# A change to a kernel

A Trainium2 kernel in raw Bass. Each change is traced through the code before it is run; then its result is given, and at the end why.

## The reference

~~~python
import numpy as np
import jax
import jax.numpy as jnp
def _softmax(x, axis=-1):
    return jax.nn.softmax(x, axis=axis)
def _gelu(x):
    return jax.nn.gelu(x, approximate=True)
def _silu(x):
    return jax.nn.silu(x)
def _sigmoid(x):
    return jax.nn.sigmoid(x)
def _layernorm(x, axis=-1, eps=1e-05):
    m = jnp.mean(x, axis=axis, keepdims=True)
    v = jnp.var(x, axis=axis, keepdims=True)
    return (x - m) / jnp.sqrt(v + eps)
def _scatter_add(tgt, idx, src, axis=0):
    return tgt.at[idx].add(src)
def _segment_sum(src, seg, n):
    return jax.ops.segment_sum(src, seg, n)
kernel_name = 'mk_adj_resnorm_d1_adj_r2_d9d0b1'
def setup_inputs(seed: int=0):
    np.random.seed(seed)
    _w = jnp.asarray
    def _rec_inputs():
        import jax
        import jax.numpy as jnp
        _gk = jax.random.key(seed)
        x = -0.0005207 + 1.001 * jax.random.normal(jax.random.fold_in(_gk, 1), (8192, 128), jnp.float32)
        _a = jax.random.bernoulli(jax.random.fold_in(_gk, 2), 0.000488281, (8192, 8192))
        _a = jnp.logical_or(_a, jnp.swapaxes(_a, -1, -2))
        _a = jnp.logical_or(_a, jnp.eye(8192, dtype=bool))
        _af = _a.astype(jnp.float32)
        adj = _af
        return (x, adj)
    x, adj = _rec_inputs()
    def _L0_gnn_setup():
        import jax, jax.numpy as jnp
        import numpy as np
        NEG_INF = -9000000000000000.0
        NEG_SLOPE = 0.2
        key = jax.random.key(seed)
        k1, k2, k3, k4 = jax.random.split(key, 4)
        N, d_in, d_out = (4096, 128, 128)
        x = jax.random.normal(k1, (N, d_in), dtype=jnp.float32)
        adj = jax.random.randint(k2, (N, N), 0, 2).astype(jnp.float32)
        W = jax.random.normal(k3, (d_in, d_out), dtype=jnp.float32) * (1.0 / np.sqrt(d_in))
        a = jax.random.normal(k4, (2 * d_out,), dtype=jnp.float32) * (1.0 / np.sqrt(2 * d_out))
        return {'x': x, 'adj': adj, 'W': W, 'a': a}
    _L0_gnn_all = _L0_gnn_setup()
    _L0_gnn_in = {k: v for k, v in _L0_gnn_all.items() if k in ('W', 'a')}
    del _L0_gnn_all
    return {'x': x, 'adj': adj, 'L0_gnn_W': _L0_gnn_in['W'], 'L0_gnn_a': _L0_gnn_in['a']}
def reference(x, adj, L0_gnn_W, L0_gnn_a):
    import jax
    import jax.numpy as jnp
    def _L0_gnn_ref(x, adj, W, a):
        import jax, jax.numpy as jnp
        import numpy as np
        NEG_INF = -9000000000000000.0
        NEG_SLOPE = 0.2
        d_out = W.shape[1]
        Wh = x @ W
        e_src = Wh @ a[:d_out]
        e_dst = Wh @ a[d_out:]
        e = jax.nn.leaky_relu(e_src[:, None] + e_dst[None, :], NEG_SLOPE)
        N = Wh.shape[0]
        mask = (adj > 0) | jnp.eye(N, dtype=bool)
        e = jnp.where(mask, e, NEG_INF)
        alpha = jax.nn.softmax(e, axis=1)
        h = alpha @ Wh
        return h
    x = _layernorm(x + _L0_gnn_ref(x, adj, L0_gnn_W, L0_gnn_a), axis=-1)
    return x
_drawn_inputs = setup_inputs
def setup_inputs(seed=0):
    import zlib
    import numpy as np
    out = dict(_drawn_inputs(seed))
    spreads = {}
    factors = {}
    for name, (base, spread) in spreads.items():
        noise = np.random.default_rng([zlib.crc32(name.encode()), seed]).standard_normal(out[name].shape)
        drawn = base * np.exp(spread * noise) if base else spread * noise
        out[name] = jnp.asarray(drawn.astype(out[name].dtype))
    for name, factor in factors.items():
        out[name] = (out[name] * factor).astype(out[name].dtype)
    return out
~~~

## The kernel

This version passes the check below. Parts that the changes do not touch are left out, as marked.

~~~python
import concourse.bass as bass
from concourse import mybir
from contextlib import ExitStack
def gat_resnorm_kernel(nc: bass.Bass, x_dram: bass.AP, adj_dram: bass.AP, w_dram: bass.AP, a_dram: bass.AP,
# ... lines 5 to 10 stand in the diff
    AX = mybir.AxisListType
    P = 128
    N, D = x_dram.shape
    SLOPE = 0.2
# ... lines 15 to 55 stand in the diff
        x_sb = sb("x_sb", [P, NG, G, D], fp32)
        xt = sb("xt", [P, XT, GR], fp32)
        w_ext = sb("w_ext", [P, D + 2], fp32)
        wt = sb("wt", [P, D], fp32)
        a_sb = sb("a_sb", [P, 2], fp32)
        ident = sb("ident", [P, P], fp32)
        st = sb("st", [P, 2, RT], fp32)
        tmax_p = sb("tmax_p", [P, 1], fp32)
        tneg_p = sb("tneg_p", [P, 1], fp32)
        tneg = sb("tneg", [P, 1], fp32)
        wide = sb("wide", [P, 1], i32)
        above = sb("above", [P, RT], fp32)
        den = sb("den", [P, G], fp32)
        tmax = sb("tmax", [P, 1], fp32)
        shift8 = sb("shift8", [P, 1], fp32)
        shift2 = sb("shift2", [P, 1], fp32)
        q = sb("q", [P, RT], fp32)
# ... lines 73 to 79 stand in the diff
        rden = sb("rden", [P, G], fp32)
        y = sb("y", [P, G, D], fp32)
        stats = sb("stats", [P, G, 6], fp32)
        mv = sb("mv", [P, G, 2], fp32)
        eps_sb = sb("eps_sb", [P, 1], fp32)
# ... lines 85 to 92 stand in the diff
        w_max = sb("w_max", [P, 3], fp32)
        w_exp = sb("w_exp", [P, 1], fp32)
        w_add = sb("w_add", [P, 1], fp32)
        w_den = sb("w_den", [P, 3], fp32)
        w_px = sb("w_px", [P, D], fp32)
        w_pxt = sb("w_pxt", [P, D], fp32)
        w_y = sb("w_y", [P, D], fp32)
        w_o = sb("w_o", [P, D], fp32)
        w_mean = sb("w_mean", [P, 2], fp32)
        w_sq = sb("w_sq", [P, D], fp32)
        w_var = sb("w_var", [P, 1], fp32)
        w_std = sb("w_std", [P, 2], fp32)
        tr = [ctx.enter_context(nc.psum_tensor(f"tr{k}", [P, 512], fp32)) for k in range(TR)]
# ... lines 106 to 114 stand in the diff
        diag_in = sem("diag_in")
        adj_in = [sem(f"adj_in{k}") for k in range(AR)]
        zeroed = sem("zeroed")
        ident_ready = sem("ident_ready")
        consts_ready = sem("consts_ready")
        wt_psum = sem("wt_psum")
        wt_ready = sem("wt_ready")
        wa_psum = sem("wa_psum")
        wext_ready = sem("wext_ready")
        xt_psum = sem("xt_psum")
        xt_ready = sem("xt_ready")
        wh_psum = sem("wh_psum")
        st_ready = sem("st_ready")
        tmaxp_ready = sem("tmaxp_ready")
        tmax_ready = sem("tmax_ready")
        shift_ready = sem("shift_ready")
        v_ready = sem("v_ready")
        q_ready = sem("q_ready")
        above_ready = sem("above_ready")
        rhocol_ready = sem("rhocol_ready")
        tneg_step = sem("tneg_step")
        tnegp_ready = sem("tnegp_ready")
        tneg_ready = sem("tneg_ready")
        wide_ready = sem("wide_ready")
        self_step = sem("self_step")
        ones_ready = sem("ones_ready")
        whv_ready = sem("whv_ready")
        rho_psum = sem("rho_psum")
        rho_ready = sem("rho_ready")
        rho_t_psum = sem("rho_t_psum")
        rho_rows_ready = sem("rho_rows_ready")
# ... lines 146 to 152 stand in the diff
        acc_taken = sem("acc_taken")
        den_ready = sem("den_ready")
        rden_ready = sem("rden_ready")
        y_ready = sem("y_ready")
        stats_ready = sem("stats_ready")
        var_ready = sem("var_ready")
        std_ready = sem("std_ready")
        rstd_ready = sem("rstd_ready")
        o_ready = sem("o_ready")
        o_out = sem("o_out")
        w_tnext_ready = sem("w_tnext_ready")
        w_spread = sem("w_spread")
        w_trow_ready = sem("w_trow_ready")
        w_free = sem("w_free")
        w_in_adj = sem("w_in_adj")
        w_own = sem("w_own")
        w_scores = sem("w_scores")
        w_nums = sem("w_nums")
        w_tr = sem("w_tr")
        w_copied = sem("w_copied")
        w_mult = sem("w_mult")
        w_px_ready = sem("w_px_ready")
        w_pxt_psum = sem("w_pxt_psum")
        w_pxt_ready = sem("w_pxt_ready")
        w_h = sem("w_h")
        w_var_ready = sem("w_var_ready")
        w_std_ready = sem("w_std_ready")
        w_o_ready = sem("w_o_ready")
        w_out = sem("w_out")
# ... lines 182 to 225 stand in the diff
            pool.wait_ge(zeroed, 1)
# ... lines 227 to 236 stand in the diff
            pool.wait_ge(acc_taken, FIRST)
            pool.wait_ge(ones_ready, 1)
            pool.wait_ge(v_ready, 1)
            for k in range(0, RT, VC):
                piece = whv[:, k:k + VC, 0:DE]
                nc.gpsimd.tensor_tensor(piece, piece, v[:, k:k + VC].unsqueeze(2).broadcast_to([P, VC, DE]),
                                        ALU.mult).then_inc(whv_ready, 1)
            pool.wait_ge(tnegp_ready, 1)
            nc.gpsimd.partition_all_reduce(tneg[:, :], tneg_p[:, :], P,
                                           bass.bass_isa.ReduceOp.max).then_inc(tneg_ready, 1)
        @block.scalar
        def _(act):
            act.dma_start(w_ext[:, 0:D], w_dram).then_inc(w_in, 16)
            with nc.allow_non_contiguous_dma(reason="a_src and a_dst as columns"):
                act.dma_start(a_sb[:, :], a_dram.rearrange("(k p) -> p k", p=P)).then_inc(a_in, 16)
            def copy_xt(g):
                act.wait_ge(xt_psum, g + 1)
                if g >= XT:
                    act.wait_ge(wh_psum, (g - XT + 1) * (G // WB))
# ... lines 256 to 272 stand in the diff
            act.wait_ge(shift_ready, 1)
            act.wait_ge(st_ready, 1)
            act.wait_ge(above_ready, 1)
            nc.scalar.activation(rho_col[:, 0:RT], above[:, :], ACT.Exp, scale=-(1.0 - SLOPE)).then_inc(rhocol_ready, 1)
            nc.scalar.activation(v[:, :], st[:, 1, :], ACT.Exp, bias=shift2[:, :], scale=SLOPE).then_inc(v_ready, 1)
            nc.scalar.activation(q[:, :], st[:, 1, :], ACT.Exp, bias=shift8[:, :],
# ... lines 279 to 288 stand in the diff
            act.wait_ge(wide_ready, 1)
            is_wide = act.value_load(wide[0:1, 0:1], min_val=0, max_val=1)
            with act.If(is_wide > 0):
                with act.Fori(0, RT) as r:
                    act.wait_ge(w_scores, r + 1)
                    nc.scalar.activation(e_row, e_row, ACT.Exp, bias=w_max[:, 2:3], accum_out=w_den[:, 0:1])
                    nc.scalar.activation(w_exp[:, :], w_self[:, 1:2], ACT.Exp, bias=w_max[:, 2:3]).then_inc(w_nums, 1)
                    for k in range(RT):
                        act.wait_ge(w_tr, r * RT + (k + 1))
                        if k >= PR:
                            act.wait_ge(w_mult, r * RT + (k - PR + 1))
                        nc.scalar.copy(pt[:, k % PR, 0:P], tr[k % TR][:, 0:P]).then_inc(w_copied, 1)
                    act.wait_ge(w_pxt_psum, r + 1)
                    nc.scalar.copy(w_pxt[:, :], tr[0][:, 0:P]).then_inc(w_pxt_ready, 1)
                    act.wait_ge(w_var_ready, r + 1)
                    nc.scalar.activation(w_std[:, 0:1], w_var[:, :], ACT.Sqrt, scale=1.0 / D,
                                         bias=eps_sb[:, :]).then_inc(w_std_ready, 1)
        @block.vector
        def _(dve):
            nc.vector.memset(rho_col[:, RT:P], 0.0)
            nc.vector.memset(eps_sb[:, :], EPS).then_inc(consts_ready, 1)
            dve.wait_ge(wt_psum, 1)
            nc.vector.tensor_copy(wt[:, :], rho_ps[:, 0:D]).then_inc(wt_ready, 1)
            dve.wait_ge(w_in, 16)
            dve.wait_ge(wa_psum, 1)
            nc.vector.tensor_copy(w_ext[:, D:D + 2], acc[0][:, 0:2]).then_inc(wext_ready, 1)
            with dve.Fori(0, FIRST // G) as b:
                for k in range(G):
                    dve.wait_ge(wh_psum, b * G + (k + 1))
                    nc.vector.tensor_copy(whv[:, bass.ds(b * (G * WB) + k * WB, WB), :],
                                          acc_wh[k]).then_inc(acc_taken, 1)
            dve.wait_ge(acc_taken, FIRST)
            nc.vector.reduce_max(tmax_p[:, :], whv[:, :, D + 1], AX.X).then_inc(tmaxp_ready, 1)
            nc.vector.tensor_copy(st[:, :, :], whv[:, :, D:D + 2].rearrange("p t k -> p k t")).then_inc(st_ready, 1)
            dve.wait_ge(st_ready, 1)
            nc.vector.memset(whv[:, :, D:D + 1], 1.0).then_inc(ones_ready, 1)
            dve.wait_ge(tmax_ready, 1)
            nc.vector.tensor_scalar(shift8[:, :], tmax[:, :], -(1.0 - SLOPE), None, ALU.mult)
            nc.vector.tensor_scalar(shift2[:, :], tmax[:, :], -SLOPE, None, ALU.mult).then_inc(shift_ready, 1)
            nc.vector.tensor_scalar(above[:, :], st[:, 0, :], tmax[:, :], 0.0, ALU.add, ALU.max).then_inc(above_ready, 1)
# ... lines 329 to 347 stand in the diff
                    dve.wait_ge(acc_ready, g * G)
                elif not first:
# ... lines 350 to 356 stand in the diff
                    nc.vector.scalar_tensor_tensor(
                        out=num[:, a, :], in0=whv[:, bass.ds(g * G + a, 1), 0:DE].rearrange("p t d -> p (t d)"),
                        scalar=self_num[:, bass.ds(g * G + a, 1)], in1=acc[a][:, 0:DE],
                        op0=ALU.mult, op1=ALU.add).then_inc(acc_taken, 1)
            def invert_denominators(g):
                dve.wait_ge(acc_taken, g * G + (FIRST + G))
                nc.vector.tensor_scalar(den[:, :], num[:, :, D], TINY, None, ALU.max).then_inc(den_ready, 1)
                dve.wait_ge(den_ready, g + 1)
                nc.vector.reciprocal(rden[:, :], den[:, :]).then_inc(rden_ready, 1)
            def add_residual(g):
                dve.wait_ge(rden_ready, g + 1)
                for a in range(G):
                    nc.vector.scalar_tensor_tensor(out=y[:, a, :], in0=num[:, a, 0:D], scalar=rden[:, a:a + 1],
                                                   in1=x_sb[:, bass.ds(g, 1), a, :].rearrange("p g d -> p (g d)"),
                                                   op0=ALU.mult, op1=ALU.add).then_inc(y_ready, 1)
            def row_stats(g):
                for a in range(G):
                    dve.wait_ge(y_ready, g * G + (a + 1))
                    last = nc.vector.bn_stats(stats[:, a, :], y[:, a, :])
                last.then_inc(stats_ready, 1)
            def row_variances():
                for a in range(G):
                    last = nc.vector.bn_aggr(mv[:, a, :], stats[:, a, :])
                last.then_inc(var_ready, 1)
            def invert_std(g):
                dve.wait_ge(std_ready, g + 1)
                nc.vector.reciprocal(rstd[:, :], std[:, :]).then_inc(rstd_ready, 1)
            def normalise(g):
# ... lines 385 to 400 stand in the diff
            nc.vector.tensor_copy(rho_rows[:, :], rho_t_ps[0:RT, 0:P]).then_inc(rho_rows_ready, 1)
            self_loops()
            span_of_t()
            with dve.Fori(1, NP) as p:
                pair(0, p, False)
# ... lines 406 to 413 stand in the diff
                    numerators(g, 0, k, False)
                    if k == 1:
                        take_sums(g - 1)
                    elif k == 3:
                        invert_denominators(g - 1)
                    elif k == 4:
                        add_residual(g - 1)
                    elif k == 6:
                        row_stats(g - 1)
                    elif k == 8:
                        row_variances()
                    elif k == PAIR - 2:
# ... lines 426 to 433 stand in the diff
            row_stats(NG - 1)
            dve.wait_ge(stats_ready, NG)
            row_variances()
            invert_std(NG - 1)
            normalise(NG - 1)
            def wide_tile(r):
                own = [0]
                def tied(instruction, least):
# ... lines 442 to 451 stand in the diff
                tied(nc.vector.tensor_tensor(w_t[:, 1:2], w_t[:, 0:1], t_i, ALU.max), base)
                tied(nc.vector.tensor_tensor(w_max[:, 0:1], w_t[:, 1:2], s_i, ALU.add), base)
                tied(nc.vector.scalar_tensor_tensor(out=w_max[:, 1:2], in0=w_max[:, 0:1], scalar=SLOPE,
                                                    in1=w_max[:, 0:1], op0=ALU.mult, op1=ALU.max), base)
                tied(nc.vector.tensor_scalar(w_max[:, 2:3], w_max[:, 1:2], -1.0, None, ALU.mult), base)
                tied(nc.vector.tensor_tensor(w_self[:, 0:1], s_i, t_i, ALU.add), base)
                tied(nc.vector.scalar_tensor_tensor(out=w_self[:, 1:2], in0=w_self[:, 0:1], scalar=SLOPE,
                                                    in1=w_self[:, 0:1], op0=ALU.mult, op1=ALU.max), base)
                tied(nc.vector.tensor_scalar(e_row, e_row, s_i, None, ALU.add), base)
                nc.vector.scalar_tensor_tensor(out=e_row, in0=e_row, scalar=SLOPE, in1=e_row,
                                               op0=ALU.mult, op1=ALU.max).then_inc(w_scores, 1)
                dve.wait_ge(w_nums, r + 1)
                tied(nc.vector.scalar_tensor_tensor(out=w_add[:, :], in0=adj_ii, scalar=0.0, in1=w_exp[:, :],
                                                    op0=ALU.is_le, op1=ALU.mult), base)
                tied(nc.vector.tensor_tensor(w_den[:, 1:2], w_den[:, 0:1], w_add[:, :], ALU.add), base)
                tied(nc.vector.reciprocal(w_den[:, 2:3], w_den[:, 1:2]), base)
                dve.wait_ge(w_mult, r * RT + RT)
                nc.vector.scalar_tensor_tensor(out=w_px[:, :], in0=x_i, scalar=w_add[:, :], in1=acc[0][:, 0:D],
                                               op0=ALU.mult, op1=ALU.add).then_inc(w_px_ready, 1)
                dve.wait_ge(w_h, r + 1)
                tied(nc.vector.scalar_tensor_tensor(out=w_y[:, :], in0=acc[1][:, 0:D], scalar=w_den[:, 2:3], in1=x_i,
                                                    op0=ALU.mult, op1=ALU.add), base)
                tied(nc.vector.reduce_sum(w_mean[:, 0:1], w_y[:, :], AX.X), base)
                tied(nc.vector.tensor_scalar(w_mean[:, 1:2], w_mean[:, 0:1], 1.0 / D, None, ALU.mult), base)
                tied(nc.vector.tensor_scalar(w_y[:, :], w_y[:, :], w_mean[:, 1:2], None, ALU.subtract), base)
                tied(nc.vector.tensor_tensor(w_sq[:, :], w_y[:, :], w_y[:, :], ALU.mult), base)
                nc.vector.reduce_sum(w_var[:, :], w_sq[:, :], AX.X).then_inc(w_var_ready, 1)
# ... lines 479 to 499 stand in the diff
        @block.tensor
        def _(pe):
            pe.wait_ge(ident_ready, 1)
            pe.wait_ge(w_in, 16)
            nc.tensor.transpose(rho_ps[:, 0:D], w_ext[:, 0:D], ident[:, :]).then_inc(wt_psum, 1)
            def transpose_x(g):
                if g in X_PIECES:
                    pe.wait_ge(x_in[X_PIECES.index(g)], 16)
                if g >= TR:
                    pe.wait_ge(xt_ready, g - TR + 1)
                for a in range(G):
                    last = nc.tensor.transpose(tr[g % TR][:, a * P:(a + 1) * P], x_sb[:, g, a, :], ident[:, :])
                last.then_inc(xt_psum, 1)
            def project_x(g):
                pe.wait_ge(xt_ready, g + 1)
                for a in range(G):
                    k = (g * G + a) // WB
                    if k >= G and a % WB == 0:
                        pe.wait_ge(acc_taken, k - G + 1)
                    last = nc.tensor.matmul(acc_wh[k % G][:, a % WB, :], xt[:, g % XT, a * P:(a + 1) * P],
                                            w_ext[:, :], start=True, stop=True)
                    if a % WB == WB - 1:
                        last.then_inc(wh_psum, 1)
            transpose_x(0)
            pe.wait_ge(wt_ready, 1)
            pe.wait_ge(a_in, 16)
            nc.tensor.matmul(acc[0][:, 0:2], wt[:, :], a_sb[:, :], start=True, stop=True).then_inc(wa_psum, 1)
            pe.wait_ge(wext_ready, 1)
            for g in range(NG):
# ... lines 529 to 565 stand in the diff
                                           rho_col[:, a:a + 1].broadcast_to([P, P]), ident[:, :])
# ... lines 567 to 581 stand in the diff
                with pe.Fori(0, NG) as c:
                    pe.wait_ge(w_tnext_ready, c + 1)
                    for a in range(G):
# ... lines 585 to 598 stand in the diff
                            nc.tensor.matmul(acc[0][:, 0:D], pt[:, (k - 1) % PR, 0:P],
                                             x_sb[:, (k - 1) // G, (k - 1) % G, :],
                                             start=k == 1, stop=k == RT).then_inc(w_mult, 1)
                    pe.wait_ge(w_px_ready, r + 1)
                    nc.tensor.transpose(tr[0][:, 0:P], w_px[:, :], ident[:, :]).then_inc(w_pxt_psum, 1)
                    pe.wait_ge(w_pxt_ready, r + 1)
                    nc.tensor.matmul(acc[1][:, 0:D], w_pxt[:, :], w_ext[:, 0:D], start=True, stop=True).then_inc(w_h, 1)
_INS = ["x", "adj", "L0_gnn_W", "L0_gnn_a"]
_OUTS = [((8192, 128), "float32")]
def kernel(**inputs):
    import numpy as _np
    import concourse.bacc as _bacc
    from concourse import mybir as _mybir
    from concourse.bass_utils import run_bass_kernel_spmd as _run
    nc = _bacc.Bacc("TRN2", target_bir_lowering=False, num_devices=1)
    arrays, args = {}, []
    for name in _INS:
        a = _np.ascontiguousarray(inputs[name])
        arrays[f"in_{name}_dram"] = a
        args.append(nc.dram_tensor(f"in_{name}_dram", a.shape, _mybir.dt.from_np(a.dtype), kind="ExternalInput").ap())
    for i, (shape, dtype) in enumerate(_OUTS):
        dt = _mybir.dt.from_np(_np.dtype(dtype))
        args.append(nc.dram_tensor(f"out_{i}_dram", shape, dt, kind="ExternalOutput").ap())
# ... lines 622 to 624 left out
~~~

## The check

Each version is built for the chip and then run in the instruction-level simulator with its race detector on. The run must end, and the outputs must be finite and agree with the reference within bounds. A version can fail by a data race, a semaphore race, a deadlock, NaN or inf, wrong values, a read of memory that it has not written, or a refusal by the build. The simulator fills memory that was never written with NaN and refuses most reads of bytes that still belong to an earlier tile.

## Change 1, to the kernel above

~~~diff
--- before.py
+++ after.py
@@ -5,6 +5,7 @@
                        out_dram: bass.AP):
     fp32 = mybir.dt.float32
     i32 = mybir.dt.int32
+    u32 = mybir.dt.uint32
     u8 = mybir.dt.uint8
     ALU = mybir.AluOpType
     ACT = mybir.ActivationFunctionType
@@ -15,41 +16,50 @@
     EPS = 1e-5
     RT = N // P
     G = 4
+    Q = 4
+    S = P // Q
     GR = G * P
     NG = RT // G
-    CH = 1024
+    H = 2
+    CH = Q * G * H * S
+    CQ = CH // Q
     CT = CH // P
     NC = N // CH
     PAIR = 2 * CT
     NP = NC // 2
     AR = 4
-    MR = 2
-    PK = 4
+    WORDS = GR
+    WG = NC * H
+    MR = 4
+    MT = 2
     TR = 2
     PR = 4
-    LEAD = TR - 1
-    BC = CT // PK
     XT = 4
     WB = 2
     FIRST = RT // WB
     X_PIECES = [0, 1, 2, 4, 8, NG]
     DE = D + 1
-    VC = 8
+    VC = 4
     RANGE = 40.0
     TINY = 1e-30
     LOW = -1e30
     MASK_SCALE = 2.0 ** -23
-    x_tiles = x_dram.rearrange("(g p a) d -> p g a d", p=P, a=G)
-    out_tiles = out_dram.rearrange("(g p a) d -> p g a d", p=P, a=G)
-    adj_tiles = adj_dram.rearrange("(g p a) j -> p g a j", p=P, a=G)
+    nodes = dict(b=Q, a=G, h=H, r=S)
+    x_rows = x_dram.rearrange("(n b a h r) d -> r n b h a d", **nodes)
+    out_rows = out_dram.rearrange("(n b a h r) d -> r n b h a d", **nodes)
+    adj_rows = adj_dram.rearrange("(n b a h r) j -> r n h (b a) j", **nodes)
+    adj_tile_rows = adj_dram.rearrange("(n b a h r) j -> r n b h a j", **nodes)
+    def quadrant(b):
+        return slice(b * S, (b + 1) * S)
     ctx = ExitStack()
     with ctx:
         def sb(name, shape, dt):
             return ctx.enter_context(nc.sbuf_tensor(name, shape, dt))
         def sem(name):
             return ctx.enter_context(nc.semaphore(name))
-        adj_sb = sb("adj_sb", [P, AR, G, CH], fp32)
-        mask_sb = sb("mask_sb", [P, MR, G, CH], u8)
+        adj_sb = sb("adj_sb", [P, AR, Q * G, CQ], fp32)
+        mask_sb = sb("mask_sb", [P, MR, WORDS * G], u8)
+        mask_t = sb("mask_t", [P, MT, WORDS], u32)
         rho = sb("rho", [P, N], fp32)
         whv = sb("whv", [P, RT, D + 2], fp32)
         pt = sb("pt", [P, PR, GR], fp32)
@@ -73,7 +83,7 @@
         v = sb("v", [P, RT], fp32)
         rho_col = sb("rho_col", [P, P], fp32)
         rho_rows = sb("rho_rows", [RT, P], fp32)
-        diag = sb("diag", [P, NG, G, 1], fp32)
+        diag = sb("diag", [P, RT], fp32)
         top = sb("top", [P, RT], fp32)
         self_num = sb("self_num", [P, RT], fp32)
         num = sb("num", [P, G, DE], fp32)
@@ -85,8 +95,8 @@
         std = sb("std", [P, G], fp32)
         rstd = sb("rstd", [P, G], fp32)
         o_sb = sb("o_sb", [P, G, D], fp32)
-        e_row = adj_sb[:, 0:2, :, :].rearrange("p s g c -> p (s g c)")
-        t_row = adj_sb[:, 2:4, :, :].rearrange("p s g c -> p (s g c)")
+        e_row = adj_sb[:, 0:2, :, :].rearrange("p s m c -> p (s m c)")
+        t_row = adj_sb[:, 2:4, :, :].rearrange("p s m c -> p (s m c)")
         t_next = sb("t_next", [P, G], fp32)
         w_t = sb("w_t", [P, 2], fp32)
         w_self = sb("w_self", [P, 2], fp32)
@@ -106,9 +116,10 @@
         acc = [ctx.enter_context(nc.psum_tensor(f"acc{a}", [P, 512], fp32)) for a in range(G)]
         rho_ps = ctx.enter_context(nc.psum_tensor("rho_ps", [P, 512], fp32))
         rho_t_ps = ctx.enter_context(nc.psum_tensor("rho_t_ps", [P, 512], fp32))
-        rho_dram = nc.dram_tensor("rho_rows_dram", (RT, P), fp32, kind="Internal").ap()
+        rho_dram = nc.dram_tensor("rho_dram", (NG, Q, G, S), fp32, kind="Internal").ap()
         acc_wh = [t[:, :].rearrange("p (w c) -> p w c", w=WB)[:, :, 0:D + 2] for t in acc]
-        tr_mask = [[t[:, :].bitcast(u8).rearrange("p (i h) -> p i h", h=PK)[:, :, h] for h in range(PK)] for t in tr]
+        mask_bytes = [mask_t[:, k, :].bitcast(u8).rearrange("p (i a) -> p i a", a=G) for k in range(MT)]
+        pt_tiles = [pt[:, k, :].rearrange("p (b a r) -> p a b r", b=Q, a=G) for k in range(PR)]
         x_in = [sem(f"x_in{k}") for k in range(len(X_PIECES) - 1)]
         w_in = sem("w_in")
         a_in = sem("a_in")
@@ -146,7 +157,7 @@
         rho_out = sem("rho_out")
         rho_in = sem("rho_in")
         mask_ready = sem("mask_ready")
-        tr_ready = sem("tr_ready")
+        mask_t_ready = sem("mask_t_ready")
         pt_ready = sem("pt_ready")
         pt_used = sem("pt_used")
         acc_ready = sem("acc_ready")
@@ -182,44 +193,66 @@
         block = ctx.enter_context(nc.Block())
         @block.sync
         def _(sp):
-            def load_adj(g, c):
-                sp.dma_start(adj_sb[:, c % AR, :, :],
-                             adj_tiles[:, bass.ds(g, 1), :, c * CH:(c + 1) * CH]).then_inc(adj_in[c % AR], 16)
-            def store(g):
-                sp.wait_ge(o_ready, g + 1)
-                sp.dma_start(out_tiles[:, bass.ds(g, 1), :, :], o_sb[:, :, :]).then_inc(o_out, 16)
+            def load_adj(n, h, c):
+                for b in range(Q):
+                    sp.dma_start(adj_sb[quadrant(b), c % AR, :, :],
+                                 adj_rows[:, bass.ds(n, 1), h, :, c * CH + b * CQ:c * CH + (b + 1) * CQ]
+                                 ).then_inc(adj_in[c % AR], 16)
+            def spread_rho(n, h):
+                sp.dma_start(rho[:, bass.ds((n * H + h) * GR, GR)],
+                             rho_dram[bass.ds(n * H + h, 1), :, :, :].rearrange("g b a r -> g (b a r)")
+                             .broadcast_to([P, GR])).then_inc(rho_in, 16)
+            def store(n, h):
+                sp.wait_ge(o_ready, n * H + (h + 1))
+                for b in range(Q):
+                    sp.dma_start(out_rows[:, bass.ds(n, 1), b, h, :, :], o_sb[quadrant(b), :, :]).then_inc(o_out, 16)
+            def group(n, h):
+                spread_rho(n, h)
+                for c in range(NC):
+                    sp.wait_ge(mask_ready, n * (H * WG) + (h * WG + (c - AR + 1) * H))
+                    load_adj(n, h, c)
             for k in range(len(X_PIECES) - 1):
-                r = slice(X_PIECES[k], X_PIECES[k + 1])
-                sp.dma_start(x_sb[:, r, :, :], x_tiles[:, r, :, :]).then_inc(x_in[k], 16)
+                for g in range(X_PIECES[k], X_PIECES[k + 1]):
+                    for b in range(Q):
+                        sp.dma_start(x_sb[quadrant(b), g, :, :], x_rows[:, g // H, b, g % H, :, :]).then_inc(x_in[k], 16)
             for c in range(NC):
                 if c == AR:
                     sp.wait_ge(rho_rows_ready, 1)
-                    sp.dma_start(rho_dram, rho_rows[:, :]).then_inc(rho_out, 16)
-                if c == AR + 1:
-                    sp.wait_ge(rho_out, 16)
-                    sp.dma_start(rho[:, GR:N],
-                                 rho_dram[G:RT, :].rearrange("t p -> (t p)").unsqueeze(0).broadcast_to([P, N - GR])
-                                 ).then_inc(rho_in, 16)
+                    for g in range(1, NG):
+                        sp.dma_start(rho_dram[g, :, :, :].rearrange("b a r -> a b r"),
+                                     rho_rows[g * G:(g + 1) * G, :].rearrange("a (b r) -> a b r", b=Q)
+                                     ).then_inc(rho_out, 16)
                 if c >= AR:
-                    sp.wait_ge(mask_ready, (c - AR + 1) * G)
-                load_adj(0, c)
-            with sp.Fori(1, NG) as g:
-                for c in range(NC):
-                    sp.wait_ge(mask_ready, g * (NC * G) + (c - AR + 1) * G)
-                    load_adj(g, c)
-                store(g - 1)
-            store(NG - 1)
-            sp.wait_ge(o_out, 16 * NG)
+                    sp.wait_ge(mask_ready, (c - AR + 1) * H)
+                load_adj(0, 0, c)
+            sp.wait_ge(rho_out, 16 * (NG - 1))
+            for h in range(1, H):
+                group(0, h)
+                store(0, h - 1)
+            with sp.Fori(1, NG // H) as n:
+                for h in range(H):
+                    group(n, h)
+                    if h == 0:
+                        store(n - 1, H - 1)
+                    else:
+                        store(n, h - 1)
+            store(NG // H - 1, H - 1)
+            sp.wait_ge(o_out, 16 * Q * NG)
             sp.wait_ge(wide_ready, 1)
             is_wide = sp.value_load(wide[0:1, 0:1], min_val=0, max_val=1)
             with sp.If(is_wide > 0):
-                with sp.Fori(0, NG) as g:
-                    for a in range(G):
-                        sp.wait_ge(w_free, g * G + (a + 1))
-                        sp.dma_start(e_row, adj_tiles[:, bass.ds(g, 1), a, :]).then_inc(w_in_adj, 16)
-                        sp.wait_ge(w_o_ready, g * G + (a + 1))
-                        sp.dma_start(out_tiles[:, bass.ds(g, 1), a, :], w_o[:, :]).then_inc(w_out, 16)
-                sp.wait_ge(w_out, 16 * RT)
+                with sp.Fori(0, NG // H) as n:
+                    for k in range(H * G):
+                        h, a = k // G, k % G
+                        sp.wait_ge(w_free, n * (H * G) + (k + 1))
+                        for b in range(Q):
+                            sp.dma_start(e_row[quadrant(b), :],
+                                         adj_tile_rows[:, bass.ds(n, 1), b, h, a, :]).then_inc(w_in_adj, 16)
+                        sp.wait_ge(w_o_ready, n * (H * G) + (k + 1))
+                        for b in range(Q):
+                            sp.dma_start(out_rows[:, bass.ds(n, 1), b, h, a, :],
+                                         w_o[quadrant(b), :]).then_inc(w_out, 16)
+                sp.wait_ge(w_out, 16 * Q * RT)
         @block.gpsimd
         def _(pool):
             nc.gpsimd.memset(ident[:, :], 0.0).then_inc(zeroed, 1)
@@ -227,10 +260,11 @@
             nc.gpsimd.affine_select(out=ident[:, :], in_=ident[:, :], compare_op=ALU.not_equal, fill=1.0, base=0,
                                     pattern=[[-1, P]], channel_multiplier=1).then_inc(ident_ready, 1)
             with nc.allow_non_contiguous_dma(reason="the diagonal of adj"):
-                for a in range(G):
-                    pool.dma_start(diag[:, :, a, :],
-                                   bass.AP(tensor=adj_dram.tensor, offset=a * (N + 1),
-                                           ap=[[G * (N + 1), P], [GR * (N + 1), NG], [1, 1]])).then_inc(diag_in, 16)
+                for k in range(Q * H * G):
+                    b, h, a = k // (H * G), k // G % H, k % G
+                    pool.dma_start(diag[quadrant(b), h * G + a:RT:H * G],
+                                   bass.AP(tensor=adj_dram.tensor, offset=(((b * G + a) * H + h) * S) * (N + 1),
+                                           ap=[[N + 1, S], [CH * (N + 1), NG // H], [1, 1]])).then_inc(diag_in, 16)
             pool.wait_ge(tmaxp_ready, 1)
             nc.gpsimd.partition_all_reduce(tmax[:, :], tmax_p[:, :], P,
                                            bass.bass_isa.ReduceOp.max).then_inc(tmax_ready, 1)
@@ -256,17 +290,24 @@
                 nc.scalar.copy(xt[:, g % XT, :], tr[g % TR][:, :]).then_inc(xt_ready, 1)
             for g in range(NG - G):
                 copy_xt(g)
-            act.wait_ge(adj_in[0], 16)
-            for a in range(G):
-                copy_xt(NG - G + a)
-                nc.scalar.activation(mask_sb[:, 0, a, :], adj_sb[:, 0, a, :].bitcast(i32), ACT.Relu,
-                                     scale=MASK_SCALE).then_inc(mask_ready, 1)
-            def mask(g, c, first):
-                act.wait_ge(adj_in[c % AR], g * (16 * NC // AR) + 16 * (c // AR + 1))
-                if not (first and c < MR):
-                    act.wait_ge(tr_ready, g * (NC * BC) + (c - MR + 1) * BC)
-                nc.scalar.activation(mask_sb[:, c % MR, :, :], adj_sb[:, c % AR, :, :].bitcast(i32),
-                                     ACT.Relu, scale=MASK_SCALE).then_inc(mask_ready, G)
+            act.wait_ge(adj_in[0], 16 * Q)
+            def mask(slot, w, rows=slice(0, Q * G)):
+                return nc.scalar.activation(
+                    mask_sb[:, (slot * H + w) % MR, :].rearrange("p (m r a) -> p m r a", r=S, a=G)[:, rows, :, :],
+                    adj_sb[:, slot, :, :].bitcast(i32).rearrange("p m (a h r) -> p h m r a", a=G, h=H)[:, w, rows, :, :],
+                    ACT.Relu, scale=MASK_SCALE)
+            for k in range(G):
+                copy_xt(NG - G + k)
+                half = Q * G // 2
+                last = mask(0, k // 2, slice(k % 2 * half, k % 2 * half + half))
+                if k % 2 == 1:
+                    last.then_inc(mask_ready, 1)
+            def mask_chunk(g, c, first):
+                act.wait_ge(adj_in[c % AR], g * (16 * Q * NC // AR) + 16 * Q * (c // AR + 1))
+                for w in range(H):
+                    if not (first and c * H + w < MR):
+                        act.wait_ge(mask_t_ready, g * WG + (c * H + w - MR + 1))
+                    mask(c % AR, w).then_inc(mask_ready, 1)
             def std_of(g):
                 act.wait_ge(var_ready, g + 1)
                 nc.scalar.activation(std[:, :], mv[:, :, 1], ACT.Sqrt, bias=eps_sb[:, :]).then_inc(std_ready, 1)
@@ -279,10 +320,10 @@
                                  scale=1.0 - SLOPE).then_inc(q_ready, 1)
             act.wait_ge(consts_ready, 1)
             for c in range(1, NC):
-                mask(0, c, True)
+                mask_chunk(0, c, True)
             with act.Fori(1, NG) as g:
                 for c in range(NC):
-                    mask(g, c, False)
+                    mask_chunk(g, c, False)
                     if c == 2:
                         std_of(g - 1)
             std_of(NG - 1)
@@ -329,19 +370,27 @@
             dve.wait_ge(q_ready, 1)
             def self_loops():
                 dve.wait_ge(rhocol_ready, 1)
+                dve.wait_ge(diag_in, 16 * Q * H * G)
                 nc.vector.tensor_tensor(top[:, :], rho_col[:, 0:RT], q[:, :], ALU.max).then_inc(self_step, 1)
                 dve.wait_ge(self_step, 1)
-                dve.wait_ge(diag_in, 16 * G)
-                nc.vector.scalar_tensor_tensor(out=self_num[:, :], in0=diag.rearrange("p g a o -> p (g a o)"),
+                nc.vector.scalar_tensor_tensor(out=self_num[:, :], in0=diag[:, :],
                                                scalar=0.0, in1=top[:, :],
                                                op0=ALU.is_le, op1=ALU.mult).then_inc(self_step, 1)
             def span_of_t():
                 nc.vector.tensor_reduce(tneg_p[:, :], st[:, 1, :], AX.X, ALU.min).then_inc(tneg_step, 1)
                 dve.wait_ge(tneg_step, 1)
                 nc.vector.tensor_scalar(tneg_p[:, :], tneg_p[:, :], -1.0, None, ALU.mult).then_inc(tnegp_ready, 1)
-            def numerators(g, p, k, first):
-                if k % PK == 0:
-                    dve.wait_ge(tr_ready, g * (NC * BC) + p * (2 * BC) + (k // PK + 1))
+            def transpose_mask(g, p, w, first):
+                dve.wait_ge(mask_ready, g * WG + p * (2 * H) + (w + 1))
+                if not (first and w < MT):
+                    dve.wait_ge(pt_ready, g * RT + p * PAIR + (w - MT + 1) * G)
+                nc.vector.transpose(mask_t[:, w % MT, :],
+                                    mask_sb[:, w % MR, :].bitcast(u32)).then_inc(mask_t_ready, 1)
+            def numerators(g, p, k, first, final=False):
+                if k % G == 0:
+                    dve.wait_ge(mask_t_ready, g * WG + p * (2 * H) + (k // G + 1))
+                if k % G == 1 and not (final and k + G > PAIR):
+                    transpose_mask(g, p, k // G + 1, first)
                 if not isinstance(p, int) or k >= PR:
                     dve.wait_ge(pt_used, g * (RT - 1) + p * PAIR + (k - PR + 1))
                 elif k == PR - 1 and not first:
@@ -350,7 +399,7 @@
                     dve.wait_ge(pt_used, (g - 1) * (RT - 1) + (RT + k - PR + 1))
                 nc.vector.scalar_tensor_tensor(
                     out=pt[:, k % PR, :], in0=rho[:, bass.ds(g * GR, GR)], scalar=q[:, bass.ds(p * PAIR + k, 1)],
-                    in1=tr_mask[k // PK % TR][k % PK], op0=ALU.max, op1=ALU.min).then_inc(pt_ready, 1)
+                    in1=mask_bytes[k // G % MT][:, :, k % G], op0=ALU.max, op1=ALU.min).then_inc(pt_ready, 1)
             def take_sums(g):
                 for a in range(G):
                     dve.wait_ge(acc_ready, g * G + (a + 1))
@@ -385,16 +434,18 @@
                 dve.wait_ge(rstd_ready, g + 1)
                 dve.wait_ge(var_ready, g + 1)
                 if not isinstance(g, int) or g > 0:
-                    dve.wait_ge(o_out, g * 16)
+                    dve.wait_ge(o_out, g * (16 * Q))
                 for a in range(G):
                     last = nc.vector.tensor_scalar(o_sb[:, a, :], y[:, a, :], mv[:, a, 0:1], rstd[:, a:a + 1],
                                                    ALU.subtract, ALU.mult)
                 last.then_inc(o_ready, 1)
-            def pair(g, p, first):
+            def pair(g, p, first, final=False):
                 for k in range(PAIR):
-                    numerators(g, p, k, first)
+                    numerators(g, p, k, first, final)
+            transpose_mask(0, 0, 0, True)
             dve.wait_ge(rho_psum, 1)
-            nc.vector.tensor_copy(rho[:, 0:GR], rho_ps[:, :]).then_inc(rho_ready, 1)
+            nc.vector.tensor_copy(rho[:, 0:GR].rearrange("p (b a r) -> p a b r", b=Q, a=G),
+                                  rho_ps.rearrange("p (a b r) -> p a b r", b=Q, a=G)).then_inc(rho_ready, 1)
             dve.wait_ge(rho_ready, 1)
             pair(0, 0, True)
             dve.wait_ge(rho_t_psum, 1)
@@ -406,8 +457,8 @@
             dve.wait_ge(tneg_ready, 1)
             nc.vector.tensor_scalar(wide[:, :], tneg[:, :], tmax[:, :], RANGE, ALU.add, ALU.is_ge).then_inc(wide_ready, 1)
             dve.wait_ge(self_step, 2)
-            dve.wait_ge(rho_in, 16)
-            with dve.Fori(1, NG) as g:
+            def first_pair(g):
+                dve.wait_ge(rho_in, g * 16)
                 for k in range(PAIR):
                     if k == 8:
                         dve.wait_ge(stats_ready, g)
@@ -426,8 +477,14 @@
                         invert_std(g - 1)
                     elif k == PAIR - 1:
                         normalise(g - 1)
+            with dve.Fori(1, NG - 1) as g:
+                first_pair(g)
                 with dve.Fori(1, NP) as p:
                     pair(g, p, False)
+            first_pair(NG - 1)
+            with dve.Fori(1, NP - 1) as p:
+                pair(NG - 1, p, False)
+            pair(NG - 1, NP - 1, False, True)
             take_sums(NG - 1)
             invert_denominators(NG - 1)
             add_residual(NG - 1)
@@ -442,10 +499,10 @@
                     own[0] += 1
                     instruction.then_inc(w_own, 1)
                     dve.wait_ge(w_own, least + own[0])
-                s_i, t_i, adj_ii = st[:, 0, bass.ds(r, 1)], st[:, 1, bass.ds(r, 1)], diag_flat[:, bass.ds(r, 1)]
+                s_i, t_i, adj_ii = st[:, 0, bass.ds(r, 1)], st[:, 1, bass.ds(r, 1)], diag[:, bass.ds(r, 1)]
                 x_i = x_sb.rearrange("p g a d -> p (g a) d")[:, bass.ds(r, 1), :].rearrange("p t d -> p (t d)")
                 base = r * W_OWN
-                dve.wait_ge(w_in_adj, r * 16 + 16)
+                dve.wait_ge(w_in_adj, r * (16 * Q) + 16 * Q)
                 tied(nc.vector.tensor_scalar(e_row, e_row, 0.0, LOW, ALU.is_le, ALU.mult), base)
                 tied(nc.vector.tensor_tensor(e_row, e_row, t_row, ALU.add), base)
                 tied(nc.vector.reduce_max(w_t[:, 0:1], e_row, AX.X), base)
@@ -479,21 +536,23 @@
                 dve.wait_ge(w_std_ready, r + 1)
                 tied(nc.vector.reciprocal(w_std[:, 1:2], w_std[:, 0:1]), base)
                 nc.vector.tensor_scalar(w_o[:, :], w_y[:, :], w_std[:, 1:2], None, ALU.mult).then_inc(w_o_ready, 1)
-                dve.wait_ge(w_out, r * 16 + 16)
+                dve.wait_ge(w_out, r * (16 * Q) + 16 * Q)
                 dve.sem_inc(w_free, 1)
                 return own[0]
             W_OWN = 19
-            diag_flat = diag.rearrange("p g a o -> p (g a o)")
-            t_row_tiles = t_row.rearrange("p (c w a) -> p c a w", w=P, a=G)
+            t_row_tiles = t_row.rearrange("p (n b a h r) -> p n h a b r", **nodes)
             is_wide = dve.value_load(wide[0:1, 0:1], min_val=0, max_val=1)
             with dve.If(is_wide > 0):
-                dve.wait_ge(o_out, 16 * NG)
-                with dve.Fori(0, NG) as c:
-                    nc.vector.tensor_copy(t_next[:, :], st[:, 1, bass.ds(c * G, G)]).then_inc(w_tnext_ready, 1)
-                    dve.wait_ge(w_spread, c + 1)
-                    nc.vector.tensor_copy(t_row_tiles[:, bass.ds(c, 1), :, :].rearrange("p c a w -> p (c a) w"),
-                                          rho_ps[:, :].rearrange("p (a w) -> p a w", a=G)).then_inc(w_trow_ready, 1)
-                    dve.wait_ge(w_trow_ready, c + 1)
+                dve.wait_ge(o_out, 16 * Q * NG)
+                with dve.Fori(0, NG // H) as n:
+                    for h in range(H):
+                        nc.vector.tensor_copy(t_next[:, :], st[:, 1, bass.ds(n * (H * G) + h * G, G)]
+                                              ).then_inc(w_tnext_ready, 1)
+                        dve.wait_ge(w_spread, n * H + (h + 1))
+                        nc.vector.tensor_copy(t_row_tiles[:, bass.ds(n, 1), h, :, :, :].rearrange("p n a b r -> p (n a) b r"),
+                                              rho_ps.rearrange("p (a b r) -> p a b r", a=G, b=Q)
+                                              ).then_inc(w_trow_ready, 1)
+                        dve.wait_ge(w_trow_ready, n * H + (h + 1))
                 dve.sem_inc(w_free, 1)
                 with dve.Fori(0, RT) as r:
                     assert wide_tile(r) == W_OWN
@@ -529,37 +588,23 @@
                 if g + 1 < NG:
                     transpose_x(g + 1)
                 project_x(g)
-            def transpose_mask(g, p, m):
-                if m % BC == 0:
-                    pe.wait_ge(mask_ready, g * (NC * G) + p * (2 * G) + (m // BC + 1) * G)
-                words = mask_sb[:, m // BC % MR, :, :].bitcast(fp32).rearrange(
-                    "p a (c w r) -> p a c r w", w=P, r=G // PK)[:, :, m % BC // (G // PK), m % (G // PK), :]
-                for a in range(G):
-                    last = nc.tensor.transpose(tr[m % TR][:, a * P:(a + 1) * P], words[:, a, :], ident[:, :])
-                last.then_inc(tr_ready, 1)
-            def pair(g, p, first, last, final, scaled=False):
+            def pair(g, p, first, last, scaled=False):
                 for k in range(PAIR):
                     if scaled and k % VC == 0:
                         pe.wait_ge(whv_ready, p * (PAIR // VC) + (k // VC + 1))
                     n = g * RT + p * PAIR + k
-                    m = k // PK + LEAD
-                    if k % PK == 0 and (m < 2 * BC or not final):
-                        transpose_mask(g, p, m)
                     pe.wait_ge(pt_ready, n + 1)
                     for a in range(G):
                         if first and k == 0:
                             pe.wait_ge(acc_taken, (g - 1) * G + (FIRST + a + 1))
                         mm = nc.tensor.matmul(
-                            acc[a][:, 0:DE], pt[:, k % PR, a * P:(a + 1) * P],
+                            acc[a][:, 0:DE], pt_tiles[k % PR][:, a, :, :],
                             whv[:, bass.ds(p * PAIR + k, 1), 0:DE].rearrange("p t d -> p (t d)"),
                             start=first and k == 0, stop=last and k == PAIR - 1)
                         if last and k == PAIR - 1:
                             mm.then_inc(acc_ready, 1)
                         elif a == G - 1:
                             mm.then_inc(pt_used, 1)
-            pe.wait_ge(xt_ready, NG)
-            for m in range(LEAD):
-                transpose_mask(0, 0, m)
             pe.wait_ge(rhocol_ready, 1)
             for a in range(G):
                 last = nc.tensor.transpose(rho_ps[:, a * P:(a + 1) * P],
@@ -567,15 +612,14 @@
             last.then_inc(rho_psum, 1)
             pe.wait_ge(consts_ready, 1)
             nc.tensor.transpose(rho_t_ps[:, 0:P], rho_col[:, :], ident[:, :]).then_inc(rho_t_psum, 1)
-            def group(g, scaled=False, final=False):
-                pair(g, 0, True, False, False, scaled)
+            def group(g, scaled=False):
+                pair(g, 0, True, False, scaled)
                 with pe.Fori(1, NP - 1) as p:
-                    pair(g, p, False, False, False, scaled)
-                pair(g, NP - 1, False, True, final, scaled)
+                    pair(g, p, False, False, scaled)
+                pair(g, NP - 1, False, True, scaled)
             group(0, scaled=True)
-            with pe.Fori(1, NG - 1) as g:
+            with pe.Fori(1, NG) as g:
                 group(g)
-            group(NG - 1, final=True)
             pe.wait_ge(wide_ready, 1)
             is_wide = pe.value_load(wide[0:1, 0:1], min_val=0, max_val=1)
             with pe.If(is_wide > 0):
@@ -585,14 +629,14 @@
                         last = nc.tensor.transpose(rho_ps[:, a * P:(a + 1) * P],
                                                    t_next[:, a:a + 1].broadcast_to([P, P]), ident[:, :])
                     last.then_inc(w_spread, 1)
-                e_tiles = e_row.rearrange("p (c w a) -> p c a w", w=P, a=G)
+                e_tiles = e_row.rearrange("p (n b a h r) -> p n h a b r", **nodes)
                 with pe.Fori(0, RT) as r:
                     pe.wait_ge(w_nums, r + 1)
                     for k in range(RT + 1):
                         if k < RT:
                             if k >= TR:
                                 pe.wait_ge(w_copied, r * RT + (k - TR + 1))
-                            nc.tensor.transpose(tr[k % TR][:, 0:P], e_tiles[:, k // G, k % G, :],
+                            nc.tensor.transpose(tr[k % TR][:, 0:P], e_tiles[:, k // (H * G), k // G % H, k % G, :, :],
                                                 ident[:, :]).then_inc(w_tr, 1)
                         if k > 0:
                             pe.wait_ge(w_copied, r * RT + k)
~~~

### Trace

1. The diff, in order.
   - Constants and views: Q=4, S=32, H=2, CH=4·4·2·32=1024, CQ=256, NC=8, PAIR=16, NP=4, NG=16, WG=16, MR=4, MT=2. Node order becomes (n b a h r), with new DRAM views.
   - Buffers: `adj_sb` [P,4,16,256], `mask_sb` [P,4,2048] u8, new `mask_t` [P,2,512] u32, `diag` [P,64], `rho_dram` [16,4,4,32], `pt_tiles`, `mask_bytes`.
   - Semaphores: `tr_ready` becomes `mask_t_ready`.
   - Sync: every load of x and adj and every output store is split by quadrant, and rho is spread once per group.
   - Pool: 32 diagonal DMAs.
   - Scalar: one mask per window, two windows per chunk.
   - Vector: `transpose_mask` added, the last group peeled, output and wide-path counts scaled by Q.
   - Tensor: mask transposes removed, `lhsT` taken from `pt_tiles`, wide-path views changed.

2. Space. `adj_sb` stays 4·16·256·4 = 65536 bytes, `mask_sb` stays 8192, and `mask_t` adds 4096. The large tensors are adj 65536, mask 8192, mask_t 4096, rho 32768, whv 33280, pt 8192, x 32768 and xt 8192, together 193024 bytes. The small ones add about 14 KB. That is about 207 KB against the about 208 KiB the Trainium skill's SBUF page leaves usable, so it fits.

3. Mask layout. Partition 32b+r of `adj_sb` holds source row r. Its m=(b' a') index names the row block, and its columns are c·1024+b·256+(a h r). The activation writes word m·32+r with byte a for window h. A 32×32 block transpose of the words gives partition 32b+j (neighbour) and word 32m+r (target row). `mask_bytes[...][:, :, k % G]` picks neighbour tile a. The tile index is p·16+k = (2p+chunk)·8+h·4+a, matching x tile g·4+a with g=n·2+h. Rho uses the free order (b a r), equal to word order, and `pt_tiles` selects a and leaves (b r), the partition order. The values agree.

4. Is the block transpose legal? `nc.vector.transpose` works on [128,512] words in SBUF, both dims multiples of 32, source and destination both u32. The Trainium skill's Vector page gives 32×32 blocks SBUF to SBUF, which is exactly what this layout wants.

5. `mask_t` ring. The w=1 transpose at k=1 of pair p waits `pt_ready` ≥ g·64+p·16+0, so every numerator before this pair has finished with slot 1. At k=5, w=2 waits for +4, so slot 0 has been read. At k=13, w=4 waits for +12, so slot 0 (w=2, k=8..11) is free. The last pair skips w=4. In total 16·16=256 transposes match 256 masks.

6. `mask_sb` ring. Window i of a group waits `mask_t_ready` ≥ g·16+i−3, so window i−4 has been transposed. Only the first four windows of group 0 skip it. `adj_sb` reuse waits `mask_ready` ≥ (c−3)·2, meaning both windows of chunk c−4 are done. Does this close into a cycle? Group 0 window 4 needs one transpose, which `transpose_mask(0, 0, 0, True)` gives before any numerator. It does not.

7. `adj_in`. Each chunk now raises its semaphore by 4·16=64. `mask_chunk` waits g·128+64·(c//4+1), and the first activation waits `16 * Q`. For g=0, c=5 that is 128, after two loads of slot 1. The full count is required every time.

8. `rho_out`, `rho_in`, `diag_in`. Fifteen rho stores give 240, waited as `16 * (NG - 1)`. The spread for g+1 is issued after a wait that needs transposes in group g, and those follow `dve.wait_ge(rho_in, g * 16)`; no two spreads share an unresolved count. The diagonal sends 32 DMAs and waits 16·32=512.

9. `o_out`. Each store adds 64, and `normalise` waits g·64. The sync end wait is 64·16. `store(n, h)` waits `o_ready` ≥ n·2+h+1. The `o_out` counts were all scaled.

10. `x_in`. The changed loop is `for g in range(X_PIECES[k], X_PIECES[k + 1]): for b in range(Q): sp.dma_start(x_sb[quadrant(b), g, :, :], ...).then_inc(x_in[k], 16)`. Piece sizes are 1, 1, 2, 4 and 8 groups, so the totals are 64, 64, 128, 256 and 512. Before, each piece was one DMA and its total was 16. Which wait goes with it?

11. The consumer is `pe.wait_ge(x_in[X_PIECES.index(g)], 16)` in `transpose_x`. Its text is printed and no hunk reaches it: the Vector hunk ends at old line 499 and the next begins at 529, with line offset 59 on both sides. The wait therefore still asks for 16, a quarter of 64 for group 0 and 1/32 of 512 for the last piece.

12. Could something else order the missing three DMAs? `transpose_x(0)` on tensor is preceded by `ident_ready`, `w_in` and that wait. None follows from the later x DMAs. `xt_ready` and `acc_taken` come out of tensor's own work. The sync queue issues the DMAs back to back with no wait, and the Trainium skill's DMA page says completion is not FIFO per issuing engine, with two in-flight DMAs on one semaphore filling each other's count. The value 16 can thus be met by any of the four quadrant DMAs, or by pieces of several. The order of issue gives no cover.

13. Consequence for the read: `nc.tensor.transpose(tr[g % TR][...], x_sb[:, g, a, :], ident[:, :])` reads all 128 partitions while quadrants may still be in flight. The same happens at g = 1, 2, 4 and 8; for 8 to 15 one wait of 16 covers 32 DMAs.

14. Remaining places. `w_in_adj` and `w_out` waits are scaled by Q. The rho copy from PSUM uses (a b r) to (b a r), 512 elements on both sides. `VC=4` gives 16 pieces, and the PE's wait p·4+k//4+1 agrees. No second fault appears.

15. Weighing. The one fault is the stale threshold of 16 on `x_in`. It is structural on every schedule and met at tensor's first x access. It has two faces: the wait can be met by different increments of unordered DMAs, and the transpose behind it races with the unfinished quadrants. The wait comes before the read, so the semaphore race is expected first, with the data race on `x_sb` the close alternative.

Verdict before the run: it fails with a semaphore race (chance of passing: 3 in 100).

### Result

The version was refused by the build.

~~~text
AssertionError: matmul: the stationary operand (lhsT) lowers to [[2048, 128], [128, 4], [1, 32]], which must be a [K, M] pattern with exactly one free dimension (got 3 dims including the partition dim); slice or rearrange lhsT so its free dims merge (the compiler back end: "RHS AP can only have one free dimension")
  line 559, in gat_resnorm_kernel: @block.tensor
  line 620, in _: group(0, scaled=True)
  line 616, in group: pair(g, 0, True, False, scaled)
  line 600, in pair: mm = nc.tensor.matmul(
~~~

## Trying a fix

The message gives the stationary operand as [[2048, 128], [128, 4], [1, 32]]: partitions, then b at step 128 and r at step 1. `pt_tiles[k % PR][:, a, :, :]` takes (b r) out of a slot laid out (b a r), so its two free dims cannot merge, and a stationary operand may have one. The change set this off with its word order. The slot can be laid out (a b r). `mask` can supply that by permuting its output words, one b per activation with three free dims, with rho in the same order. The wide transposes take `e_tiles` at steps 256 and 1, the same slip if data is stationary, as the Trainium skill's TensorE page puts it; a permuted copy in rho mends it. Steps 10 to 13 also hold: `x_in` waits for 16 against 64 to 512.

~~~diff
--- before.py
+++ after.py
@@ -120,5 +120,4 @@
         acc_wh = [t[:, :].rearrange("p (w c) -> p w c", w=WB)[:, :, 0:D + 2] for t in acc]
         mask_bytes = [mask_t[:, k, :].bitcast(u8).rearrange("p (i a) -> p i a", a=G) for k in range(MT)]
-        pt_tiles = [pt[:, k, :].rearrange("p (b a r) -> p a b r", b=Q, a=G) for k in range(PR)]
         x_in = [sem(f"x_in{k}") for k in range(len(X_PIECES) - 1)]
         w_in = sem("w_in")
@@ -220,5 +219,5 @@
                     sp.wait_ge(rho_rows_ready, 1)
                     for g in range(1, NG):
-                        sp.dma_start(rho_dram[g, :, :, :].rearrange("b a r -> a b r"),
+                        sp.dma_start(rho_dram[g, :, :, :],
                                      rho_rows[g * G:(g + 1) * G, :].rearrange("a (b r) -> a b r", b=Q)
                                      ).then_inc(rho_out, 16)
@@ -292,13 +291,17 @@
                 copy_xt(g)
             act.wait_ge(adj_in[0], 16 * Q)
-            def mask(slot, w, rows=slice(0, Q * G)):
-                return nc.scalar.activation(
-                    mask_sb[:, (slot * H + w) % MR, :].rearrange("p (m r a) -> p m r a", r=S, a=G)[:, rows, :, :],
-                    adj_sb[:, slot, :, :].bitcast(i32).rearrange("p m (a h r) -> p h m r a", a=G, h=H)[:, w, rows, :, :],
-                    ACT.Relu, scale=MASK_SCALE)
+            def mask(slot, w, blocks=range(Q)):
+                for b in blocks:
+                    last = nc.scalar.activation(
+                        mask_sb[:, (slot * H + w) % MR, :].rearrange(
+                            "p (m b r a) -> p b m r a", m=G, b=Q, r=S)[:, b, :, :, :],
+                        adj_sb[:, slot, b * G:(b + 1) * G, :].bitcast(i32).rearrange(
+                            "p m (a h r) -> p h m r a", a=G, h=H)[:, w, :, :, :],
+                        ACT.Relu, scale=MASK_SCALE)
+                return last
             for k in range(G):
                 copy_xt(NG - G + k)
-                half = Q * G // 2
-                last = mask(0, k // 2, slice(k % 2 * half, k % 2 * half + half))
+                half = Q // 2
+                last = mask(0, k // 2, range(k % 2 * half, k % 2 * half + half))
                 if k % 2 == 1:
                     last.then_inc(mask_ready, 1)
@@ -333,5 +336,5 @@
                 with act.Fori(0, RT) as r:
                     act.wait_ge(w_scores, r + 1)
-                    nc.scalar.activation(e_row, e_row, ACT.Exp, bias=w_max[:, 2:3], accum_out=w_den[:, 0:1])
+                    nc.scalar.activation(rho[:, :], rho[:, :], ACT.Exp, bias=w_max[:, 2:3], accum_out=w_den[:, 0:1])
                     nc.scalar.activation(w_exp[:, :], w_self[:, 1:2], ACT.Exp, bias=w_max[:, 2:3]).then_inc(w_nums, 1)
                     for k in range(RT):
@@ -445,6 +448,5 @@
             transpose_mask(0, 0, 0, True)
             dve.wait_ge(rho_psum, 1)
-            nc.vector.tensor_copy(rho[:, 0:GR].rearrange("p (b a r) -> p a b r", b=Q, a=G),
-                                  rho_ps.rearrange("p (a b r) -> p a b r", b=Q, a=G)).then_inc(rho_ready, 1)
+            nc.vector.tensor_copy(rho[:, 0:GR], rho_ps[:, :]).then_inc(rho_ready, 1)
             dve.wait_ge(rho_ready, 1)
             pair(0, 0, True)
@@ -516,6 +518,11 @@
                                                     in1=w_self[:, 0:1], op0=ALU.mult, op1=ALU.max), base)
                 tied(nc.vector.tensor_scalar(e_row, e_row, s_i, None, ALU.add), base)
-                nc.vector.scalar_tensor_tensor(out=e_row, in0=e_row, scalar=SLOPE, in1=e_row,
-                                               op0=ALU.mult, op1=ALU.max).then_inc(w_scores, 1)
+                tied(nc.vector.scalar_tensor_tensor(out=e_row, in0=e_row, scalar=SLOPE, in1=e_row,
+                                                    op0=ALU.mult, op1=ALU.max), base)
+                for g in range(NG):
+                    last = nc.vector.tensor_copy(
+                        rho[:, g * GR:(g + 1) * GR].rearrange("p (a b r) -> p a b r", a=G, b=Q),
+                        e_tiles[:, g // H, g % H, :, :, :])
+                last.then_inc(w_scores, 1)
                 dve.wait_ge(w_nums, r + 1)
                 tied(nc.vector.scalar_tensor_tensor(out=w_add[:, :], in0=adj_ii, scalar=0.0, in1=w_exp[:, :],
@@ -540,5 +547,6 @@
                 dve.sem_inc(w_free, 1)
                 return own[0]
-            W_OWN = 19
+            W_OWN = 20
+            e_tiles = e_row.rearrange("p (n b a h r) -> p n h a b r", **nodes)
             t_row_tiles = t_row.rearrange("p (n b a h r) -> p n h a b r", **nodes)
             is_wide = dve.value_load(wide[0:1, 0:1], min_val=0, max_val=1)
@@ -564,5 +572,6 @@
             def transpose_x(g):
                 if g in X_PIECES:
-                    pe.wait_ge(x_in[X_PIECES.index(g)], 16)
+                    piece = X_PIECES.index(g)
+                    pe.wait_ge(x_in[piece], 16 * Q * (X_PIECES[piece + 1] - g))
                 if g >= TR:
                     pe.wait_ge(xt_ready, g - TR + 1)
@@ -599,5 +608,5 @@
                             pe.wait_ge(acc_taken, (g - 1) * G + (FIRST + a + 1))
                         mm = nc.tensor.matmul(
-                            acc[a][:, 0:DE], pt_tiles[k % PR][:, a, :, :],
+                            acc[a][:, 0:DE], pt[:, k % PR, a * P:(a + 1) * P],
                             whv[:, bass.ds(p * PAIR + k, 1), 0:DE].rearrange("p t d -> p (t d)"),
                             start=first and k == 0, stop=last and k == PAIR - 1)
@@ -630,5 +639,4 @@
                                                    t_next[:, a:a + 1].broadcast_to([P, P]), ident[:, :])
                     last.then_inc(w_spread, 1)
-                e_tiles = e_row.rearrange("p (n b a h r) -> p n h a b r", **nodes)
                 with pe.Fori(0, RT) as r:
                     pe.wait_ge(w_nums, r + 1)
@@ -637,5 +645,5 @@
                             if k >= TR:
                                 pe.wait_ge(w_copied, r * RT + (k - TR + 1))
-                            nc.tensor.transpose(tr[k % TR][:, 0:P], e_tiles[:, k // (H * G), k // G % H, k % G, :, :],
+                            nc.tensor.transpose(tr[k % TR][:, 0:P], rho[:, k * P:(k + 1) * P],
                                                 ident[:, :]).then_inc(w_tr, 1)
                         if k > 0:
~~~

Each stationary operand becomes 128 contiguous words. Mask words, both rho paths and `pt` share the order (a b r), so the values should agree, and the mask counts stay, because only the last of four activations signals. The `x_in` thresholds become 64, 64, 128, 256 and 512. No space is added. The wide path gains one tied step, hence `W_OWN` of 20. The remaining risk is a count in the wide path or an unrun main loop that the refusal hid. Chance of passing: 77 in 100.

The patched version failed with a data race.

~~~text
RaceCondition: Single-core race (core 0)
WRITE(pt) without proper synchronization with prior op READ(pt) which is PE instruction #4152, but this WRITE is only synchronized with PE instructions through #4151.
Prior Instruction I-3992 :  PE Matmult out=[dt.float32@acc0_set:[[512, 128], [1, 129]]] in=[dt.float32@whv_set:R[PE_tmp_3990][[8320, 128], [1, 129]], dt.float32@pt_set:[[2048, 128], [1, 128]]] start_tensor_calc=False stop_tensor_calc=False tile_size=(128, 128) tile_position=(0, 0) 
[cut]
~~~

### A second try, on top of the first

The refusal is gone, and a fault it hid now shows: PE's matmul into `acc0`, #4152, reads a `pt` slot that a later write takes while ordered only through #4151. The change peels the last pair with `pair(NG - 1, NP - 1, False, True)`, so p is the integer 3. `numerators` takes the full count only where p is no integer or k >= PR. For k of 0 to 3 the peeled pair falls into the branches for a group's start, whose counts belong to the previous group and were met long ago. The pair before ended waiting at k=15 for 2*16+12 within the group, so for steps k=0 to 11. The write at k=0 reuses the slot of step k=12, whose first matmul is into `acc[0]`: one past the covered ones, as printed. A repair must give every nonzero p the ordinary wait.

~~~diff
--- before.py
+++ after.py
@@ -395,5 +395,5 @@
                 if k % G == 1 and not (final and k + G > PAIR):
                     transpose_mask(g, p, k // G + 1, first)
-                if not isinstance(p, int) or k >= PR:
+                if not isinstance(p, int) or p > 0 or k >= PR:
                     dve.wait_ge(pt_used, g * (RT - 1) + p * PAIR + (k - PR + 1))
                 elif k == PR - 1 and not first:
~~~

For g=15 and p=3, k=0 now waits for 15*63+48-3, the increment behind step k=12 of the pair before, and k=1 to 3 follow in step. PE reaches those without the new write, so no deadlock arises. Pairs with p=0 or a loop value keep their branches, and no count changes. The peeled pair stands at the end of the main work, so little is left unrun beyond the last group's output and the comparison of values. Chance of passing: 90 in 100.

The patched version passed the check.

The pass confirms the pair: one run of 128 for `lhsT`, then the `pt_used` wait. It cures the fault; the patched version was not run on a chip. `mask` now issues four activations for a whole window, and two for a half, where it issued one. The `x_in` counts and the wide path's `rho` copies were not tested alone, and no result shows that branch taken. "Each stationary operand becomes 128 contiguous words" is false: `rho_col[:, a:a + 1].broadcast_to([P, P])` repeats one word.

## Why change 1 failed

The deciding rule comes from the build's message: a stationary operand may have one free dimension. Having the right elements in the right order does not satisfy it. Before the change, the operand was `pt[:, k % PR, a * P:(a + 1) * P]`, one run.

The second rule is that a write into a ring slot must be ordered after another engine's last read of that slot, here by the `pt_used` wait. Before the change, every pair after p = 0 ran under `dve.Fori(1, NP)`, so p was no integer and `not isinstance(p, int)` chose the full `pt_used` count.

On a chip. The build refuses this version, so no program exists and nothing reaches a chip.

The trace in hindsight. Step 3 met the deciding place. It noted that "`pt_tiles` selects a and leaves (b r)" and closed on the values, never on whether the matmul may take that pattern. Legality was tested only for the DVE transpose, in step 4. The strides were computable: 128 against a run of 32.

Steps 10 to 13 found a real fault, though not the first one met. The patched version waits on `x_in` for the full count of each piece.

Step 14's "No second fault appears" is false, and so is step 15's "The one fault". Step 1 listed the last group as peeled, but no step put p = 3 into `numerators`. At k = 0 the `pt_used` wait was then for 14·63 + 61 = 943, where 15·63 + 48 − 3 = 990 is needed. The run after the first try showed this as a data race on `pt`.

Step 14 also passed over the wide path's `e_tiles` transpose operand with its split b and r dims. The patched version replaces it; whether the build would have refused it was not run.

To carry over. When a layout change hands a matmul a rearranged stationary operand, write out its [step, count] pairs and check that the free dims merge into one, apart from checking the element order. When a loop's last trip is peeled, rerun every `isinstance` test on its index with the new constant.
